# A change to a kernel

A Trainium2 kernel in raw Bass. Each change is traced through the code before it is run; then its result is given, and at the end why.

## The inputs

From the reference program:

~~~python
kernel_name = 'mk_rec_standalone_d1_rec_r8_645f4d'
~~~

The reference program's inputs, by name, type and shape:

~~~text
r_dense_x: float32 [512, 13]
r_sparse_x: int32 [512, 26]
L0_rec_emb: float32 [26, 6250, 128]
L0_rec_bw0: float32 [13, 512]
L0_rec_bb0: float32 [512]
L0_rec_bw1: float32 [512, 256]
L0_rec_bb1: float32 [256]
L0_rec_bw2: float32 [256, 128]
L0_rec_bb2: float32 [128]
L0_rec_tw0: float32 [479, 1024]
L0_rec_tb0: float32 [1024]
L0_rec_tw1: float32 [1024, 1024]
L0_rec_tb1: float32 [1024]
L0_rec_tw2: float32 [1024, 512]
L0_rec_tb2: float32 [512]
L0_rec_tw3: float32 [512, 256]
L0_rec_tb3: float32 [256]
L0_rec_tw4: float32 [256, 1]
L0_rec_tb4: float32 [1]
~~~

## The kernel

This version passes the check below.

~~~python
from contextlib import ExitStack
import numpy as np
import concourse.bass as bass
from concourse import mybir
from concourse.alu_op_type import AluOpType as ALU
F32 = mybir.dt.float32
F32R = mybir.dt.float32r
I32 = mybir.dt.int32
U32 = mybir.dt.uint32
ACT = mybir.ActivationFunctionType
P = 128
BATCH, DENSE = 512, 13
CHUNKS = BATCH // P
TABLES, VOCAB, DIM = 26, 6250, 128
FEATS = TABLES + 1
QUAD = 32
HALVES = 2
HALF = P // HALVES
PER_GATHER = P // HALF
GATHERS = TABLES // PER_GATHER
LOT = 4
LOTS = -(-GATHERS // LOT)
QUADS = P // QUAD
PAIR_COLS = QUAD + FEATS
GROUPS = HALF // QUADS
BANKS = 4
BANK_GROUPS = GROUPS // BANKS
SET = 11
LAST = FEATS - 2 * SET
HOPS = (SET - 1) // 2
SET_COLS = SET - 1
PAIR_TILES = 3
PAIR_ROWS = [SET * SET, 2 * SET * LAST + (LAST - 1) * (LAST - 1), 2 * SET * HOPS]
TILE_ROWS = [PAIR_ROWS[0], PAIR_ROWS[1], PAIR_ROWS[2] + 1]
PINS = [16, 32, 32]
B0, B1, B2 = 512, 256, 128
T0, T1, T2, T3 = 1024, 1024, 512, 256
NB = 512
TOP_ROWS = T1 + T2 + 2 * T3
LO_COLS = 256
SMALL = 8
def pair_order():
    def within(base, flat):
        return base + flat // SET_COLS, base + flat % SET_COLS
    across = [(SET + n, m) for n in range(SET) for m in range(SET)]
    last = [(n, 2 * SET + m) for n in range(2 * SET) for m in range(LAST)]
    last += [(2 * SET + n, 2 * SET + 1 + m) for n in range(LAST - 1) for m in range(LAST - 1)]
    inside = [within(base, n * SET + 1 + h) for base in (0, SET) for n in range(SET_COLS) for h in range(HOPS)]
    inside += [within(base, SET_COLS * SET_COLS + HOPS + h) for base in (0, SET) for h in range(HOPS)]
    return [across, last, inside]
def pair_weights(w, bias):
    out = np.zeros((PAIR_TILES, P, w.shape[1]), w.dtype)
    placed = set()
    for i, rows in enumerate(pair_order()):
        for row, (n, m) in enumerate(rows):
            a, b = max(n, m), min(n, m)
            if a != b and (a, b) not in placed:
                placed.add((a, b))
                out[i, row] = w[DIM + a * (a - 1) // 2 + b]
    assert len(placed) == FEATS * (FEATS - 1) // 2
    out[PAIR_TILES - 1, PAIR_ROWS[PAIR_TILES - 1]] = bias
    return out
def by_partition(w):
    k, n = w.shape
    return np.ascontiguousarray(w.reshape(k // P, P, n).transpose(1, 0, 2).reshape(P, k // P * n))
def flat(ap, offset, dims):
    return bass.AP(tensor=ap.tensor, offset=offset, ap=dims)
def after(eng, sem, count):
    if count > 0:
        eng.wait_ge(sem, count)
def rec_kernel(nc, x_turned, sparse, emb, bw, small, w0_bot, w0_pairs, w1, w2, w3_in, top_rows, scratch, out):
    with ExitStack() as ctx:
        def sb(name, shape, dt=F32, scope=ctx):
            return scope.enter_context(nc.sbuf_tensor(name, shape, dt))
        def sem(name):
            return ctx.enter_context(nc.semaphore(name))
        w0h = sb("w0h", [P, PAIR_TILES, T0], F32R)
        w1h = sb("w1h", [P, T0 // P, T1], F32R)
        w2h = sb("w2h", [P, T1 // P, T2], F32R)
        with ExitStack() as early:
            w0r = sb("w0r", [P, PAIR_TILES, T0], F32, early)
            w1r = sb("w1r", [P, T0 // P, T1], F32, early)
            w2r = sb("w2r", [P, T1 // P, T2], F32, early)
        w0l = sb("w0l", [P, PAIR_TILES, T0], F32R)
        w1l = sb("w1l", [P, T0 // P, T1], F32R)
        w2l = sb("w2l", [P, T1 // P, T2], F32R)
        bot_part = sb("bot_part", [P, CHUNKS - 1, T0])
        small_in = sb("small_in", [P, SMALL])
        c0, c1, c2, bias4 = small_in[:, 0:4], small_in[:, 4:6], small_in[:, 6:7], small_in[0:1, 7:8]
        ident = sb("ident", [P, P])
        botT = sb("botT", [P, BATCH])
        rows = sb("rows", [P, HALVES * GATHERS, DIM])
        featT = sb("featT", [P, HALVES, HALF, QUAD])
        pairs = sb("pairs", [P, PAIR_TILES, P])
        index = sb("index", [P, CHUNKS, HALVES * GATHERS], U32)
        with ExitStack() as early:
            x0T = sb("x0T", [DENSE, BATCH], F32, early)
            h1T = sb("h1T", [P, B1 // P, BATCH], F32, early)
            v0 = sb("v0", [DENSE, B0], F32, early)
        w3h = sb("w3h", [P, T2 // P, T3], F32R)
        with ExitStack() as early:
            w3r = sb("w3r", [P, T2 // P, T3], F32, early)
        w3l = sb("w3l", [P, T2 // P, T3], F32R)
        with ExitStack() as early:
            index_raw = sb("index_raw", [P, CHUNKS, HALVES * GATHERS], I32, early)
            index_tmp = sb("index_tmp", [P, CHUNKS, HALVES * GATHERS], F32, early)
            index_base = sb("index_base", [P, CHUNKS, HALVES * GATHERS], I32, early)
            v1 = sb("v1", [P, B0 // P, B1], F32, early)
            v2 = sb("v2", [P, B1 // P, B2], F32, early)
            h0T = sb("h0T", [P, B0 // P, BATCH], F32, early)
        dots = sb("dots", [P, FEATS, HALF])
        y2h = sb("y2h", [P, T2 // P, P], F32R)
        y2l = sb("y2l", [P, T2 // P, P], F32R)
        top = sb("top", [P, TOP_ROWS])
        bias1, bias2 = top[:, 0:T1], top[:, T1:T1 + T2]
        bias3, w4 = top[:, T1 + T2:T1 + T2 + T3], top[:, T1 + T2 + T3:TOP_ROWS]
        with ExitStack() as early:
            botTh = sb("botTh", [P, BATCH], F32R, early)
            botTl = sb("botTl", [P, BATCH], F32R, early)
        y_evac = sb("y_evac", [P, 2, NB])
        with ExitStack() as early:
            wbh = sb("wbh", [P, T0], F32R, early)
            wbr = sb("wbr", [P, T0], F32, early)
        with ExitStack() as early:
            sb("wbh_again", [P, T0], F32R, early)
            wbl = sb("wbl", [P, T0], F32R, early)
        y_split = sb("y_split", [P, 2, 2, NB], F32R)
        yh, yl = y_split[:, :, 0, :], y_split[:, :, 1, :]
        xh = sb("xh", [P, PAIR_TILES, P], F32R)
        xl = sb("xl", [P, PAIR_TILES, P], F32R)
        ident_r = xl[:, 0, :]
        y3 = y_evac[:, 1, 0:T3]
        y4c = sb("y4c", [P, 1])
        y4 = sb("y4", [1, P])
        def banks(name, n=1):
            return ctx.enter_context(nc.psum_tensor(name, [P, n * NB], F32))[:]
        acc = [banks("acc0"), banks("acc1")]
        turned = [banks("turned0"), banks("turned1")]
        feat = banks("feat", BANKS)
        def feat_bank(j):
            return feat[:, j * NB:(j + 1) * NB]
        def acc_of(c, half):
            return acc[half]
        bottom_banks = acc + [feat_bank(2), feat_bank(3)]
        s_sparse, s_dense, s_small, s_w3, s_top, s_one = map(
            sem, ("sparse_in", "dense_in", "small_in", "w3_in", "top_rows_in", "ones_set"))
        s_v = [sem(f"bottom_weights{i}_in") for i in range(3)]
        s_base, s_ident0, s_ident, s_chain, s_index, s_pad = map(
            sem, ("index_base_set", "ident_zero", "ident_set", "index_chain", "index_ready", "pad_set"))
        s_wh, s_wb, s_wl, s_identr = map(sem, ("weight_hi", "weight_hi_in_psum", "weight_lo_halves", "ident_rounded"))
        s_l0b, s_h0, s_l1b, s_h1, s_l2b, s_bot = map(
            sem, ("bot0_done", "h0_ready", "bot1_done", "h1_ready", "bot2_done", "botT_ready"))
        s_gather = [sem(f"gathered{j}") for j in range(HALVES * LOTS)]
        s_ft, s_fa, s_fd, s_fb = map(sem, ("lot_turned", "lot_copied_act", "lot_copied_dve", "bot_feature_copied"))
        s_z, s_za, s_zd = map(sem, ("dots_done", "dots_copied_act", "dots_copied_dve"))
        s_scr = [sem(f"scratch{h}_written") for h in range(HALVES)]
        s_pin = [[sem(f"half{h}_pairs{i}_in") for i in range(PAIR_TILES)] for h in range(HALVES)]
        s_bh, s_bl, s_pre, s_prea, s_pred = map(
            sem, ("bot_hi", "bot_lo", "bot_part_done", "bot_part_copied_act", "bot_part_copied_dve"))
        s_xhp, s_xlp = map(sem, ("pairs_hi", "pairs_lo"))
        s_l = [sem(f"layer{i}_done") for i in range(4)]
        s_e = [sem(f"layer{i}_copied") for i in range(3)]
        s_t = [sem(f"layer{i}_turned") for i in range(3)]
        s_yh = [sem(f"layer{i}_hi") for i in range(2)]
        s_yl = [sem(f"layer{i}_lo") for i in range(2)]
        s_w3h, s_w3l, s_y2h, s_y2l, s_y3, s_y4c, s_l4, s_y4, s_out = map(
            sem, ("w3_hi", "w3_lo", "y2_hi", "y2_lo", "layer3_copied", "layer4_sum", "layer4_turned", "out_ready",
                  "out_written"))
        def two(w, k):
            return w[:, k:k + 2, :].rearrange("p k n -> p (k n)")
        pieces, sources = [(wbr[:], wbh[:], wbl[:])], [w0_bot]
        for i in range(PAIR_TILES):
            pieces.append((w0r[:, i, :], w0h[:, i, :], w0l[:, i, :]))
            sources.append(w0_pairs[i])
        for k in range(T0 // P):
            pieces.append((w1r[:, k, :], w1h[:, k, :], w1l[:, k, :]))
            sources.append(w1[k * P:(k + 1) * P, :])
        UPPER = len(pieces)
        NEAR = UPPER - 2
        for k in range(0, T1 // P, 2):
            pieces.append((two(w2r, k), two(w2h, k), two(w2l, k)))
            sources.append(w2[:, k * T2:(k + 2) * T2])
        total = len(pieces)
        s_piece = [sem(f"weights{n}_in") for n in range(total)]
        PARTS = 2 * (CHUNKS - 1)
        part_banks = [turned[g % 2] for g in range(PARTS)]
        def bot_part_out(eng, copy, g, done):
            eng.wait_ge(s_pre, g + 1)
            copy(bot_part[:, g // 2, g % 2 * NB:(g % 2 + 1) * NB], part_banks[g]).then_inc(done, 1)
        def layer3_block(c):
            return (feat_bank(0) if c == CHUNKS - 1 else turned[0])[:, 0:T3]
        def y2_half(y2, half):
            return y2[:, 2 * half:2 * half + 2, :].rearrange("p k b -> p (k b)")
        def lot_size(j):
            return min(LOT, GATHERS - LOT * j)
        def lot_out(h, j):
            n = PER_GATHER * lot_size(j)
            at = 1 + PER_GATHER * LOT * j
            return (featT[:, h, :, at:at + n].rearrange("d b n -> d n b"),
                    feat_bank(j)[:, 0:n * HALF].rearrange("d (n b) -> d n b", b=HALF))
        GROUP_COLS = NB // BANK_GROUPS
        def dot_quadrant(h, q):
            at = q * GROUPS
            block_ = feat[QUAD * q:QUAD * q + FEATS, :].rearrange("n (g c) -> n c g", c=GROUP_COLS)
            return dots[HALF * h:HALF * h + FEATS, :, at:at + GROUPS], block_[:, q * FEATS:(q + 1) * FEATS, :]
        def dots_free(eng, c, h):
            after(eng, s_pin[h][0], PINS[0] * c)
            after(eng, s_pin[h][1], PINS[1] * c)
            after(eng, s_scr[h], 32 * c)
        def products(h, n0, ns, m0, ms):
            return dots[HALF * h + n0:HALF * h + n0 + ns, m0:m0 + ms, :]
        def pair_rows(h, i, row, n):
            return pairs[row:row + n, i, h * HALF:(h + 1) * HALF]
        def across_out(eng, c, h):
            eng.wait_ge(s_za, HALVES * c + h + 1)
            eng.wait_ge(s_zd, HALVES * c + h + 1)
            after(eng, s_xlp, PAIR_TILES * c)
            eng.dma_start(pair_rows(h, 0, 0, PAIR_ROWS[0]), products(h, SET, SET, 0, SET)).then_inc(s_pin[h][0], 16)
        FIRST_PACED = 36
        block = ctx.enter_context(nc.Block())
        @block.sync
        def _(sp):
            sp.dma_start(index_raw[:], sparse).then_inc(s_sparse, 16)
            sp.dma_start(x0T[:], x_turned).then_inc(s_dense, 16)
            sp.dma_start(v0[:], bw[0]).then_inc(s_v[0], 16)
            def load_piece(n):
                sp.dma_start(pieces[n][0], sources[n]).then_inc(s_piece[n], 16)
            sp.dma_start(v1[:], bw[1]).then_inc(s_v[1], 16)
            sp.dma_start(v2[:], bw[2]).then_inc(s_v[2], 16)
            for n in range(UPPER):
                load_piece(n)
            def pairs_back(c, h):
                sp.wait_ge(s_za, HALVES * c + h + 1)
                sp.wait_ge(s_zd, HALVES * c + h + 1)
                after(sp, s_pin[h][2], PINS[2] * c)
                for t in range(2):
                    sp.dma_start(scratch[h, t], products(h, t * SET, SET, t * SET, SET_COLS)).then_inc(s_scr[h], 16)
                after(sp, s_xlp, PAIR_TILES * c)
                if (c, h) == (0, 0):
                    sp.wait_ge(s_one, 1)
                both = 2 * SET * LAST
                sp.dma_start(pair_rows(h, 1, 0, both), products(h, 0, 2 * SET, 2 * SET, LAST)).then_inc(s_pin[h][1], 16)
                sp.dma_start(pair_rows(h, 1, both, PAIR_ROWS[1] - both),
                             products(h, 2 * SET, LAST - 1, 2 * SET + 1, LAST - 1)).then_inc(s_pin[h][1], 16)
                sp.wait_ge(s_scr[h], 32 * (c + 1))
                base = h * 2 * SET * SET_COLS
                main = 2 * SET_COLS * HOPS
                sp.dma_start(pair_rows(h, 2, 0, main),
                             flat(scratch, (base + 1) * HALF,
                                  [[SET * HALF, 2 * SET_COLS], [HALF, HOPS], [1, HALF]])).then_inc(s_pin[h][2], 16)
                sp.dma_start(pair_rows(h, 2, main, 2 * HOPS),
                             flat(scratch, (base + SET_COLS * SET_COLS + HOPS) * HALF,
                                  [[SET * SET_COLS * HALF, 2], [HALF, HOPS], [1, HALF]])).then_inc(s_pin[h][2], 16)
            def write_out(c):
                sp.wait_ge(s_y4, c + 1)
                sp.dma_start(flat(out, c * P, [[P, 1], [1, P]]), y4[:]).then_inc(s_out, 16)
            for c in range(CHUNKS):
                for h in range(HALVES):
                    pairs_back(c, h)
                if c == 0:
                    for n in range(UPPER, total):
                        load_piece(n)
                    sp.wait_ge(s_bot, 1)
                    sp.dma_start(w3r[:].rearrange("p k n -> p (k n)"), w3_in).then_inc(s_w3, 16)
                    sp.dma_start(top[:], flat(top_rows, 0, [[0, P], [1, TOP_ROWS]])).then_inc(s_top, 16)
                else:
                    write_out(c - 1)
            write_out(CHUNKS - 1)
            sp.wait_ge(s_out, 16 * CHUNKS)
        @block.gpsimd
        def _(pool):
            for t in range(PER_GATHER):
                pool.iota(index_base[t * HALF:(t + 1) * HALF], pattern=[[0, CHUNKS * HALVES], [PER_GATHER * VOCAB, GATHERS]],
                          base=t * VOCAB, channel_multiplier=0).then_inc(s_base, 1)
            pool.wait_ge(s_base, PER_GATHER)
            pool.memset(ident[:], 0.0).then_inc(s_ident0, 1)
            pool.wait_ge(s_ident0, 1)
            pool.affine_select(out=ident[:], in_=ident[:], compare_op=ALU.not_equal, fill=1.0, base=0,
                               pattern=[[-1, P]], channel_multiplier=1).then_inc(s_ident, 1)
            table = emb.rearrange("t v d -> (t v) d")
            def fill_pace(g):
                if g == 14:
                    pool.wait_ge(s_wb, 6)
                if g == 16:
                    pool.wait_ge(s_h1, B1 // P)
                if g == 18:
                    pool.wait_ge(s_ft, LOTS)
                if g == 20:
                    pool.wait_ge(s_z, 1)
                if g == 24:
                    pool.wait_ge(s_ft, LOTS + 1)
                if g == 26:
                    pool.wait_ge(s_ft, LOTS + 2)
                if g == 29:
                    pool.wait_ge(s_ft, 2 * LOTS)
                if g == 31:
                    pool.wait_ge(s_z, 2)
            def chunk_pace(c, i):
                lots = HALVES * LOTS * (c + 1)
                if c == 0 and i == 1:
                    pool.wait_ge(s_ft, lots + 1)
                if c > 0 and i == 0:
                    pool.wait_ge(s_l[2], 2 * c - 1)
                if c > 0 and i == 1:
                    pool.wait_ge(s_l[2], 2 * c)
                if i == 3:
                    pool.wait_ge(s_l[0], 2 * c + 1)
                if c > 0 and i == 5:
                    pool.wait_ge(s_l[3], c)
                if i == 6:
                    pool.wait_ge(s_t[0], 2 * c + 1)
                if i == 8:
                    pool.wait_ge(s_t[0], 2 * c + 2)
                if i == 10:
                    pool.wait_ge(s_ft, lots + 2)
                if i == 12:
                    pool.wait_ge(s_ft, lots + LOTS)
                if i == 15:
                    pool.wait_ge(s_z, 2 * c + 3)
                if i == 17:
                    pool.wait_ge(s_l[1], 2 * c + 1)
                if i == 18:
                    pool.wait_ge(s_ft, lots + LOTS + 2)
                if i == 19:
                    pool.wait_ge(s_ft, lots + 2 * LOTS)
                if i == 21:
                    pool.wait_ge(s_l[1], 2 * c + 2)
                if i == 22:
                    pool.wait_ge(s_z, 2 * c + 4)
                if i == 24:
                    pool.wait_ge(s_t[1], 2 * c + 2)
            def pace(g):
                if g < FIRST_PACED:
                    fill_pace(g)
                else:
                    chunk_pace((g - FIRST_PACED) // (HALVES * GATHERS), (g - FIRST_PACED) % (HALVES * GATHERS))
            def gather_lot(c, h, j):
                after(pool, s_ft, HALVES * LOTS * (c - 1) + LOTS * h + j + 1)
                for g in range(LOT * j, LOT * j + lot_size(j)):
                    i = h * GATHERS + g
                    pace(c * HALVES * GATHERS + i)
                    pool.indirect_dma_start(
                        rows[:, i, :], None, table,
                        bass.IndirectOffsetOnAxis(ap=index[:, c, i:i + 1], axis=0)).then_inc(s_gather[LOTS * h + j], 16)
            for c in range(CHUNKS):
                for h in range(HALVES):
                    pool.wait_ge(s_index, min(HALVES * c + h, 2) + 1)
                    for j in range(LOTS):
                        gather_lot(c, h, j)
        @block.scalar
        def _(act):
            act.dma_start(small_in[:], small).then_inc(s_small, 16)
            def weight_hi(n):
                raw, hi, _ = pieces[n]
                act.wait_ge(s_piece[n], 16)
                nc.scalar.copy(hi, raw).then_inc(s_wh, 1)
            def feature_lot(c, h, j):
                act.wait_ge(s_ft, LOTS * (HALVES * c + h) + j + 1)
                nc.scalar.copy(*lot_out(h, j)).then_inc(s_fa, 1)
            def dots_out(c, h):
                dots_free(act, c, h)
                act.wait_ge(s_z, HALVES * c + h + 1)
                nc.scalar.copy(*dot_quadrant(h, 0))
                nc.scalar.copy(*dot_quadrant(h, 1)).then_inc(s_za, 1)
                across_out(act, c, h)
            def split_hi(layer, c, half):
                act.wait_ge(s_t[layer], 2 * c + half + 1)
                nc.scalar.activation(yh[:, half, :], turned[half][:], ACT.Relu).then_inc(s_yh[layer], 1)
            def pairs_hi(c, i):
                for h in range(HALVES):
                    act.wait_ge(s_pin[h][i], PINS[i] * (c + 1))
                after(act, s_l[0], 2 * c)
                nc.scalar.copy(xh[0:TILE_ROWS[i], i, :], pairs[0:TILE_ROWS[i], i, :]).then_inc(s_xhp, 1)
            def layer2_out(c, half):
                act.wait_ge(s_t[2], 2 * c + half + 1)
                nc.scalar.activation(y2_half(y2h, half), turned[half][:, 0:T2 // 2], ACT.Relu).then_inc(s_y2h, 1)
            def layer4_out(c):
                act.wait_ge(s_l4, c + 1)
                after(act, s_out, 16 * c)
                nc.scalar.activation(y4[:], turned[1][0:1, 0:P], ACT.Relu,
                                     bias=bias4).then_inc(s_y4, 1)
            def bottom0(o):
                act.wait_ge(s_l0b, o + 1)
                nc.scalar.activation(h0T[:, o, :], bottom_banks[o][:], ACT.Relu,
                                     bias=c0[:, o:o + 1]).then_inc(s_h0, 1)
            def bottom1(o):
                act.wait_ge(s_l1b, o + 1)
                nc.scalar.activation(h1T[:, o, :], turned[o][:], ACT.Relu, bias=c1[:, o:o + 1]).then_inc(s_h1, 1)
            def bottom2():
                act.wait_ge(s_l2b, 1)
                nc.scalar.activation(botT[:], turned[0][:], ACT.Relu, bias=c2).then_inc(s_bot, 1)
            def bottom2_hi():
                act.wait_ge(s_bot, 1)
                nc.scalar.copy(botTh[:], botT[:]).then_inc(s_bh, 1)
            act.wait_ge(s_small, 16)
            for o in range(B0 // P):
                bottom0(o)
            act.wait_ge(s_ident, 1)
            nc.scalar.copy(ident_r, ident[:]).then_inc(s_identr, 1)
            for n in range(0, 5):
                weight_hi(n)
            act.wait_ge(s_pad, 1)
            feature_lot(0, 0, 0)
            for n in range(5, 7):
                weight_hi(n)
            for o in range(B1 // P):
                bottom1(o)
            bottom2()
            feature_lot(0, 0, 2)
            bottom2_hi()
            weight_hi(7)
            dots_out(0, 0)
            weight_hi(8)
            feature_lot(0, 1, 0)
            bot_part_out(act, nc.scalar.copy, 0, s_prea)
            weight_hi(9)
            bot_part_out(act, nc.scalar.copy, 2, s_prea)
            weight_hi(NEAR)
            bot_part_out(act, nc.scalar.copy, PARTS - 2, s_prea)
            feature_lot(0, 1, 2)
            bot_part_out(act, nc.scalar.copy, PARTS - 1, s_prea)
            dots_out(0, 1)
            weight_hi(NEAR + 1)
            def chunk(c):
                end = c == CHUNKS - 1
                pairs_hi(c, 0)
                if c > 0:
                    layer2_out(c - 1, 1)
                pairs_hi(c, 1)
                pairs_hi(c, 2)
                if c == 0:
                    feature_lot(1, 0, 0)
                split_hi(0, c, 0)
                if c > 0:
                    layer4_out(c - 1)
                split_hi(0, c, 1)
                if c > 0 and not end:
                    feature_lot(c + 1, 0, 0)
                if c == 0:
                    weight_hi(UPPER)
                    act.wait_ge(s_w3, 16)
                    nc.scalar.copy(w3h[:], w3r[:]).then_inc(s_w3h, 1)
                if not end:
                    feature_lot(c + 1, 0, 2)
                    if c == 0:
                        weight_hi(UPPER + 1)
                    dots_out(c + 1, 0)
                    if c == 0:
                        weight_hi(UPPER + 2)
                    feature_lot(c + 1, 1, 0)
                    if c == 0:
                        weight_hi(UPPER + 3)
                    feature_lot(c + 1, 1, 2)
                split_hi(1, c, 0)
                if not end:
                    dots_out(c + 1, 1)
                split_hi(1, c, 1)
                layer2_out(c, 0)
            for c in range(CHUNKS):
                chunk(c)
            layer2_out(CHUNKS - 1, 1)
            layer4_out(CHUNKS - 1)
        @block.vector
        def _(dve):
            nc.vector.memset(pairs[96:P, :, :], 1.0).then_inc(s_one, 1)
            dve.wait_ge(s_sparse, 16)
            def indices(n, part):
                raw, tmp = part(index_raw), part(index_tmp)
                nc.vector.tensor_scalar(tmp, raw, 0.0, float(VOCAB), ALU.is_lt, ALU.mult).then_inc(s_chain, 1)
                dve.wait_ge(s_chain, 3 * n + 1)
                nc.vector.tensor_tensor(tmp, tmp, raw, ALU.add).then_inc(s_chain, 1)
                dve.wait_ge(s_chain, 3 * n + 2)
                nc.vector.tensor_scalar(tmp, tmp, 0.0, float(VOCAB - 1), ALU.max, ALU.min).then_inc(s_chain, 1)
                dve.wait_ge(s_base, PER_GATHER)
                dve.wait_ge(s_chain, 3 * n + 3)
                nc.vector.tensor_tensor(part(index), tmp, part(index_base), ALU.add).then_inc(s_index, 1)
            indices(0, lambda t: t[:, 0, 0:GATHERS])
            indices(1, lambda t: t[:, 0, GATHERS:])
            indices(2, lambda t: t[:, 1:, :])
            nc.vector.memset(featT[:, :, :, FEATS:QUAD], 0.0).then_inc(s_pad, 1)
            def weight_lo(n):
                raw_, hi, lo = pieces[n]
                for x in range(2):
                    if n < NEAR:
                        cols = slice(x * NB, (x + 1) * NB)
                        dve.wait_ge(s_wb, 2 * n + x + 1)
                        ins = nc.vector.tensor_tensor(lo[:, cols], raw_[:, cols], acc[x], ALU.subtract)
                    else:
                        dve.wait_ge(s_wh, n + 1)
                        for at in range(x * NB, (x + 1) * NB, LO_COLS):
                            cols = slice(at, at + LO_COLS)
                            ins = nc.vector.tensor_tensor(lo[:, cols], raw_[:, cols], hi[:, cols].bitcast(F32),
                                                          ALU.subtract)
                    ins.then_inc(s_wl, 1)
            def feature_lot(c, h, j):
                dve.wait_ge(s_ft, LOTS * (HALVES * c + h) + j + 1)
                nc.vector.tensor_copy(*lot_out(h, j)).then_inc(s_fd, 1)
            def bot_feature(c, h):
                dve.wait_ge(s_bot, 1)
                at = c * P + h * HALF
                nc.vector.tensor_copy(featT[:, h, :, 0].rearrange("d (g s) -> d s g", s=QUADS),
                                      botT[:, at:at + HALF].rearrange("d (s g) -> d s g", s=QUADS)).then_inc(s_fb, 1)
            def dots_out(c, h):
                dots_free(dve, c, h)
                dve.wait_ge(s_z, HALVES * c + h + 1)
                nc.vector.tensor_copy(*dot_quadrant(h, 2))
                nc.vector.tensor_copy(*dot_quadrant(h, 3)).then_inc(s_zd, 1)
            def pairs_lo(c, i):
                dve.wait_ge(s_xhp, PAIR_TILES * c + i + 1)
                n = TILE_ROWS[i]
                nc.vector.tensor_tensor(xl[0:n, i, :], pairs[0:n, i, :], xh[0:n, i, :].bitcast(F32),
                                        ALU.subtract).then_inc(s_xlp, 1)
            def copy_out(layer, c, half):
                if layer == 2:
                    dve.wait_ge(s_l[2], 2 * c + half + 1)
                    cols = slice(half * T2 // 2, (half + 1) * T2 // 2)
                    nc.vector.tensor_tensor(y_evac[:, 0, cols], acc_of(c, half)[:, cols], bias2[:, cols],
                                            ALU.add).then_inc(s_e[2], 1)
                    return
                dve.wait_ge(s_l[layer], 2 * c + half + 1)
                if layer == 0 and c > 0:
                    ins = nc.vector.tensor_tensor(y_evac[:, half, :], acc_of(c, half)[:],
                                                  bot_part[:, c - 1, half * NB:(half + 1) * NB], ALU.add)
                elif layer == 0:
                    ins = nc.vector.tensor_copy(y_evac[:, half, :], acc_of(c, half)[:])
                else:
                    ins = nc.vector.tensor_tensor(y_evac[:, half, :], acc_of(c, half)[:],
                                                  bias1[:, half * NB:(half + 1) * NB], ALU.add)
                ins.then_inc(s_e[layer], 1)
            def split_lo(layer, c, half):
                dve.wait_ge(s_yh[layer], 2 * c + half + 1)
                nc.vector.scalar_tensor_tensor(out=yl[:, half, :], in0=turned[half][:], scalar=0.0,
                                               in1=yh[:, half, :].bitcast(F32), op0=ALU.max,
                                               op1=ALU.subtract).then_inc(s_yl[layer], 1)
            def w3_lo():
                dve.wait_ge(s_w3h, 1)
                for k in range(T2 // P):
                    ins = nc.vector.tensor_tensor(w3l[:, k, :], w3r[:, k, :], w3h[:, k, :].bitcast(F32), ALU.subtract)
                ins.then_inc(s_w3l, 1)
            def layer2_lo(c, half):
                dve.wait_ge(s_y2h, 2 * c + half + 1)
                nc.vector.scalar_tensor_tensor(out=y2_half(y2l, half), in0=turned[half][:, 0:T2 // 2], scalar=0.0,
                                               in1=y2_half(y2h, half).bitcast(F32), op0=ALU.max,
                                               op1=ALU.subtract).then_inc(s_y2l, 1)
            def layer3_out(c):
                dve.wait_ge(s_l[3], c + 1)
                nc.vector.tensor_tensor(y3, layer3_block(c), bias3, ALU.add).then_inc(s_y3, 1)
                dve.wait_ge(s_y3, c + 1)
                nc.vector.scalar_tensor_tensor(out=y3, in0=y3, scalar=0.0, in1=w4, op0=ALU.max, op1=ALU.mult,
                                               accum_out=y4c[:, 0:1]).then_inc(s_y4c, 1)
            for n in range(0, 3):
                weight_lo(n)
            feature_lot(0, 0, 1)
            weight_lo(3)
            weight_lo(4)
            feature_lot(0, 0, 3)
            bot_feature(0, 0)
            bot_feature(0, 1)
            weight_lo(5)
            dve.wait_ge(s_bh, 1)
            nc.vector.tensor_tensor(botTl[:], botT[:], botTh[:].bitcast(F32), ALU.subtract).then_inc(s_bl, 1)
            dots_out(0, 0)
            weight_lo(6)
            bot_part_out(dve, nc.vector.tensor_copy, 1, s_pred)
            weight_lo(7)
            feature_lot(0, 1, 1)
            weight_lo(8)
            bot_part_out(dve, nc.vector.tensor_copy, 3, s_pred)
            weight_lo(9)
            feature_lot(0, 1, 3)
            dots_out(0, 1)
            weight_lo(NEAR)
            def chunk(c):
                end = c == CHUNKS - 1
                pairs_lo(c, 0)
                if c > 0:
                    copy_out(2, c - 1, 1)
                    layer2_lo(c - 1, 0)
                    layer2_lo(c - 1, 1)
                pairs_lo(c, 1)
                pairs_lo(c, 2)
                copy_out(0, c, 0)
                if c > 0:
                    layer3_out(c - 1)
                if c == 0:
                    weight_lo(NEAR + 1)
                split_lo(0, c, 0)
                copy_out(0, c, 1)
                split_lo(0, c, 1)
                if c == 0:
                    weight_lo(UPPER)
                if not end:
                    feature_lot(c + 1, 0, 1)
                    bot_feature(c + 1, 0)
                    feature_lot(c + 1, 0, 3)
                    bot_feature(c + 1, 1)
                    if c == 0:
                        w3_lo()
                    dots_out(c + 1, 0)
                if c == 0:
                    dve.wait_ge(s_top, 16)
                copy_out(1, c, 0)
                if c == 0:
                    weight_lo(UPPER + 1)
                if not end:
                    feature_lot(c + 1, 1, 1)
                    if c == 0:
                        weight_lo(UPPER + 2)
                    feature_lot(c + 1, 1, 3)
                split_lo(1, c, 0)
                copy_out(1, c, 1)
                if not end:
                    dots_out(c + 1, 1)
                if c == 0:
                    weight_lo(UPPER + 3)
                split_lo(1, c, 1)
                copy_out(2, c, 0)
            for c in range(CHUNKS):
                chunk(c)
            copy_out(2, CHUNKS - 1, 1)
            for half in range(2):
                layer2_lo(CHUNKS - 1, half)
            layer3_out(CHUNKS - 1)
        @block.tensor
        def _(pe):
            def turn_lot(c, h, j):
                half = HALVES * c + h
                pe.wait_ge(s_gather[LOTS * h + j], 16 * lot_size(j) * (c + 1))
                if j == 0:
                    after(pe, s_za, half)
                    after(pe, s_zd, half)
                for i in range(lot_size(j)):
                    ins = nc.tensor.transpose(feat_bank(j)[:, i * P:(i + 1) * P],
                                              rows[:, h * GATHERS + LOT * j + i, :], ident[:])
                ins.then_inc(s_ft, 1)
            def dots_of(c, h):
                half = HALVES * c + h
                pe.wait_ge(s_fa, 2 * half + 2)
                pe.wait_ge(s_fd, 2 * half + 2)
                pe.wait_ge(s_fb, half + 1)
                (sample_pairs if half < HALVES * CHUNKS - 1 else single_samples)(h)
            def sample_pairs(h):
                for g in range(GROUPS):
                    for q in range(0, QUADS, 2):
                        samples = featT[:, h, QUADS * g + q:QUADS * g + q + 2, :]
                        at = g * GROUP_COLS + q * FEATS
                        ins = nc.tensor.matmul(
                            feat[QUAD * q:QUAD * q + PAIR_COLS, at:at + 2 * FEATS].rearrange("n (s m) -> n s m", s=2),
                            samples.rearrange("d s n -> d (s n)")[:, 0:PAIR_COLS], samples[:, :, 0:FEATS],
                            start=True, stop=True)
                ins.then_inc(s_z, 1)
            def single_samples(h):
                for g in range(GROUPS):
                    for q in range(QUADS):
                        sample = featT[:, h, QUADS * g + q, 0:FEATS]
                        at = g * GROUP_COLS + q * FEATS
                        ins = nc.tensor.matmul(feat[QUAD * q:QUAD * q + FEATS, at:at + FEATS], sample, sample,
                                               start=True, stop=True)
                ins.then_inc(s_z, 1)
            def product(dst, ah, al, wh, wl, first, end, lo_ready=None):
                nc.tensor.matmul(dst, ah, wh, start=first, stop=False)
                nc.tensor.matmul(dst, ah, wl, start=False, stop=False)
                if lo_ready is not None:
                    pe.wait_ge(*lo_ready)
                return nc.tensor.matmul(dst, al, wh, start=False, stop=end)
            def bot_times_w0(dst, c, half):
                at, cols = slice(c * P, (c + 1) * P), slice(half * NB, (half + 1) * NB)
                return product(dst[:], botTh[:, at], botTl[:, at], wbh[:, cols], wbl[:, cols], True, c > 0)
            def bot_parts(gs):
                for g in gs:
                    after(pe, s_pred if g % 2 else s_prea, g // 2)
                    bot_times_w0(part_banks[g], g // 2 + 1, g % 2).then_inc(s_pre, 1)
            def keep_going(bank, times):
                for _ in range(times):
                    nc.tensor.matmul(bank[:], wbh[:, 0:P], wbh[:, 0:NB], start=True, stop=True)
            def hi_back(n):
                if n == 0:
                    pe.wait_ge(s_identr, 1)
                    pe.wait_ge(s_h0, 2)
                pe.wait_ge(s_wh, n + 1)
                for x in range(2):
                    after(pe, s_wl, 2 * (n - 1) + x + 1)
                    nc.tensor.matmul(acc[x], ident_r, pieces[n][1][:, x * NB:(x + 1) * NB],
                                     start=True, stop=True).then_inc(s_wb, 1)
            def layer0(c, half, k, end=False):
                if half == 0:
                    pe.wait_ge(s_xhp, PAIR_TILES * c + k + 1)
                if (c, half) == (0, 0):
                    pe.wait_ge(s_wl, 2 * (k + 2))
                lo_ready = (s_xlp, PAIR_TILES * c + k + 1) if half == 0 else None
                n = TILE_ROWS[k]
                cols = slice(half * NB, (half + 1) * NB)
                ins = product(acc_of(c, half)[:], xh[0:n, k, :], xl[0:n, k, :], w0h[0:n, k, cols], w0l[0:n, k, cols],
                              k == 0 and c > 0, end, lo_ready)
                if end:
                    ins.then_inc(s_l[0], 1)
            def layer1(c, half, k, lo_ready=None):
                if (c, half) == (0, 0):
                    pe.wait_ge(s_wl, 2 * (1 + PAIR_TILES + k + 1))
                cols = slice(half * NB, (half + 1) * NB)
                src, at = k // 4, slice((k % 4) * P, (k % 4 + 1) * P)
                ins = product(acc_of(c, half)[:], yh[:, src, at], yl[:, src, at], w1h[:, k, cols], w1l[:, k, cols],
                              k == 0, k == T0 // P - 1, lo_ready)
                if k == T0 // P - 1:
                    ins.then_inc(s_l[1], 1)
            def layer2(c, half, ks, lo_ready=None):
                cols = slice(half * T2 // 2, (half + 1) * T2 // 2)
                for k in ks:
                    if c == 0:
                        pe.wait_ge(s_wl, 2 * (UPPER + k // 2 + 1))
                    src, at = k // 4, slice((k % 4) * P, (k % 4 + 1) * P)
                    ins = product(acc_of(c, half)[:, cols], yh[:, src, at], yl[:, src, at],
                                  w2h[:, k, cols], w2l[:, k, cols], k == 0, k == T1 // P - 1, lo_ready)
                    lo_ready = None
                    if k == T1 // P - 1:
                        ins.then_inc(s_l[2], 1)
            def turn(layer, c, half):
                pe.wait_ge(s_e[layer], 2 * c + half + 1)
                if layer == 0 and c == 0 and half == 0:
                    pe.wait_ge(s_prea, PARTS // 2 + 1)
                    pe.wait_ge(s_pred, PARTS // 2 - 1)
                elif layer == 0 and half == 0:
                    after(pe, s_y3, c)
                elif layer == 0:
                    after(pe, s_y4, c)
                for i in range(NB // P):
                    ins = nc.tensor.transpose(turned[half][:, i * P:(i + 1) * P],
                                              y_evac[:, half, i * P:(i + 1) * P], ident[:])
                ins.then_inc(s_t[layer], 1)
            def hi_ready(layer, c, half):
                pe.wait_ge(s_yh[layer], 2 * c + half + 1)
                return s_yl[layer], 2 * c + half + 1
            def turn2(c, half):
                pe.wait_ge(s_e[2], 2 * c + half + 1)
                for i in range(2):
                    at = (2 * half + i) * P
                    ins = nc.tensor.transpose(turned[half][:, i * P:(i + 1) * P],
                                              y_evac[:, 0, at:at + P], ident[:])
                ins.then_inc(s_t[2], 1)
            def layer3_hi(c, half):
                pe.wait_ge(s_y2h, 2 * c + half + 1)
                for k in range(2 * half, 2 * half + 2):
                    nc.tensor.matmul(layer3_block(c), y2h[:, k, :], w3h[:, k, :], start=(k == 0), stop=False)
                    nc.tensor.matmul(layer3_block(c), y2h[:, k, :], w3l[:, k, :], start=False, stop=False)
            def layer3_lo(c, half):
                pe.wait_ge(s_y2l, 2 * c + half + 1)
                for k in range(2 * half, 2 * half + 2):
                    ins = nc.tensor.matmul(layer3_block(c), y2l[:, k, :], w3h[:, k, :], start=False,
                                           stop=(k == T2 // P - 1))
                if half == 1:
                    ins.then_inc(s_l[3], 1)
            def layer3(c):
                if c == 0:
                    pe.wait_ge(s_w3l, 1)
                if c == CHUNKS - 1:
                    layer3_hi(c, 0)
                    turn2(c, 1)
                else:
                    pe.wait_ge(s_y2l, 2 * c + 1)
                    layer3_hi(c, 0)
                layer3_lo(c, 0)
                layer3_hi(c, 1)
                layer3_lo(c, 1)
            def layer4(c):
                pe.wait_ge(s_y4c, c + 1)
                nc.tensor.transpose(turned[1][0:1, 0:P], y4c[:, 0:1], ident[:]).then_inc(s_l4, 1)
            pe.wait_ge(s_dense, 16)
            pe.wait_ge(s_v[0], 16)
            for o in range(B0 // P):
                nc.tensor.matmul(bottom_banks[o][:], v0[:, o * P:(o + 1) * P], x0T[:], start=True,
                                 stop=True).then_inc(s_l0b, 1)
            pe.wait_ge(s_v[1], 16)
            for k in range(B0 // P):
                pe.wait_ge(s_h0, k + 1)
                for o in range(B1 // P):
                    ins = nc.tensor.matmul(turned[o][:], v1[:, k, o * P:(o + 1) * P], h0T[:, k, :],
                                           start=(k == 0), stop=(k == B0 // P - 1))
                    if k == B0 // P - 1:
                        ins.then_inc(s_l1b, 1)
                if k < 3:
                    hi_back(k)
                if k == 1:
                    pe.wait_ge(s_h0, B0 // P)
                    turn_lot(0, 0, 0)
            turn_lot(0, 0, 1)
            hi_back(3)
            pe.wait_ge(s_v[2], 16)
            for k in range(B1 // P):
                pe.wait_ge(s_h1, k + 1)
                ins = nc.tensor.matmul(turned[0][:], v2[:, k, :], h1T[:, k, :], start=(k == 0),
                                       stop=(k == B1 // P - 1))
            ins.then_inc(s_l2b, 1)
            hi_back(4)
            turn_lot(0, 0, 2)
            turn_lot(0, 0, 3)
            hi_back(5)
            dots_of(0, 0)
            hi_back(6)
            pe.wait_ge(s_bh, 1)
            pe.wait_ge(s_bl, 1)
            bot_parts(range(0, 1))
            turn_lot(0, 1, 0)
            bot_parts(range(1, 2))
            hi_back(7)
            turn_lot(0, 1, 1)
            hi_back(8)
            bot_parts(range(2, 4))
            hi_back(9)
            bot_parts(range(4, 6))
            turn_lot(0, 1, 2)
            turn_lot(0, 1, 3)
            pe.wait_ge(s_wl, 2 * (NEAR - 1) + 1)
            keep_going(acc[0], 3)
            dots_of(0, 1)
            for half in range(2):
                pe.wait_ge(s_wl, 2 * (NEAR - 1) + half + 1)
                bot_times_w0(acc_of(0, half), 0, half)
            pe.wait_ge(s_prea, PARTS // 2)
            keep_going(turned[0], 8)
            turn_lot(1, 0, 0)
            def chunk(c):
                end = c == CHUNKS - 1
                layer0(c, 0, 0)
                if c > 0:
                    turn2(c - 1, 1)
                layer0(c, 1, 0)
                if c > 0:
                    layer3(c - 1)
                layer0(c, 0, 1)
                layer0(c, 0, 2, end=True)
                layer0(c, 1, 1)
                turn(0, c, 0)
                if c > 0:
                    layer4(c - 1)
                layer0(c, 1, 2, end=True)
                layer1(c, 0, 0, hi_ready(0, c, 0))
                layer1(c, 0, 1)
                turn(0, c, 1)
                layer1(c, 0, 2)
                if not end:
                    if c > 0:
                        turn_lot(c + 1, 0, 0)
                    turn_lot(c + 1, 0, 1)
                layer1(c, 0, 3)
                layer1(c, 1, 0)
                if not end:
                    turn_lot(c + 1, 0, 2)
                    turn_lot(c + 1, 0, 3)
                layer1(c, 1, 1)
                layer1(c, 1, 2)
                layer1(c, 1, 3)
                layer1(c, 0, 4, hi_ready(0, c, 1))
                layer1(c, 0, 5)
                if not end:
                    dots_of(c + 1, 0)
                layer1(c, 0, 6)
                layer1(c, 0, 7)
                layer1(c, 1, 4)
                if not end:
                    turn_lot(c + 1, 1, 0)
                    turn_lot(c + 1, 1, 1)
                layer1(c, 1, 5)
                turn(1, c, 0)
                if not end:
                    turn_lot(c + 1, 1, 2)
                    turn_lot(c + 1, 1, 3)
                layer1(c, 1, 6)
                layer1(c, 1, 7)
                if not end:
                    dots_of(c + 1, 1)
                layer2(c, 0, range(0, 2), hi_ready(1, c, 0))
                turn(1, c, 1)
                layer2(c, 0, range(2, 4))
                layer2(c, 1, range(0, 4))
                layer2(c, 0, range(4, 8), hi_ready(1, c, 1))
                layer2(c, 1, range(4, 6))
                turn2(c, 0)
                layer2(c, 1, range(6, 8))
            for c in range(CHUNKS):
                chunk(c)
            layer3(CHUNKS - 1)
            layer4(CHUNKS - 1)
def kernel(**inputs):
    import concourse.bacc as bacc
    from concourse.bass_utils import run_bass_kernel_spmd as run
    nc = bacc.Bacc("TRN2", target_bir_lowering=False, num_devices=1)
    bw = [np.ascontiguousarray(inputs["L0_rec_bw%d" % i]) for i in range(3)]
    bb = [np.ascontiguousarray(inputs["L0_rec_bb%d" % i]) for i in range(3)]
    tw = [np.ascontiguousarray(inputs["L0_rec_tw%d" % i]) for i in range(5)]
    tb = [np.ascontiguousarray(inputs["L0_rec_tb%d" % i]) for i in range(5)]
    sparse = np.ascontiguousarray(inputs["r_sparse_x"])
    small = np.zeros((P, SMALL), np.float32)
    for at, column in ((0, bb[0]), (4, bb[1]), (6, bb[2])):
        small[:, at:at + column.size // P] = column.reshape(-1, P).T
    small[:, 7] = tb[4][0]
    arrays = {
        "in_x_turned": np.ascontiguousarray(np.asarray(inputs["r_dense_x"]).T),
        "in_sparse": np.ascontiguousarray(
            sparse.reshape(CHUNKS, HALVES, QUADS, GROUPS, GATHERS, PER_GATHER).transpose(5, 3, 2, 0, 1, 4)
            .reshape(P, CHUNKS * HALVES * GATHERS)),
        "in_emb": np.ascontiguousarray(inputs["L0_rec_emb"]),
        "in_bw0": bw[0], "in_bw1": by_partition(bw[1]), "in_bw2": by_partition(bw[2]),
        "in_small": small,
        "in_w0_bot": np.ascontiguousarray(tw[0][0:DIM]), "in_w0_pairs": pair_weights(tw[0], tb[0]),
        "in_w1": tw[1], "in_w2": by_partition(tw[2]), "in_w3": by_partition(tw[3]),
        "in_top_rows": np.concatenate([tb[1], tb[2], tb[3], tw[4].reshape(-1)]),
    }
    aps = {}
    for name, a in arrays.items():
        aps[name] = nc.dram_tensor(name, a.shape, mybir.dt.from_np(a.dtype), kind="ExternalInput").ap()
    scratch = nc.dram_tensor("pair_scratch", (HALVES, 2, SET, SET_COLS, HALF), F32, kind="Internal").ap()
    out = nc.dram_tensor("out_y", (BATCH, 1), F32, kind="ExternalOutput").ap()
    rec_kernel(nc, aps["in_x_turned"], aps["in_sparse"], aps["in_emb"], [aps["in_bw%d" % i] for i in range(3)],
               aps["in_small"], aps["in_w0_bot"], aps["in_w0_pairs"], aps["in_w1"], aps["in_w2"], aps["in_w3"],
               aps["in_top_rows"], scratch, out)
    result = run(nc, [arrays], core_ids=[0])
    return result.results[0]["out_y"]
~~~

## The check

Each version is built for the chip and then run in the instruction-level simulator with its race detector on. The run must end, and the outputs must be finite and agree with the reference within bounds. A version can fail by a data race, a semaphore race, a deadlock, NaN or inf, wrong values, a read of memory that it has not written, or a refusal by the build. The simulator fills memory that was never written with NaN and refuses most reads of bytes that still belong to an earlier tile.

## Change 1, to the kernel above

~~~diff
--- before.py
+++ after.py
@@ -450,8 +450,10 @@
                     feature_lot(c + 1, 1, 0)
                     if c == 0:
                         weight_hi(UPPER + 3)
+                        split_hi(1, c, 0)
                     feature_lot(c + 1, 1, 2)
-                split_hi(1, c, 0)
+                if c > 0:
+                    split_hi(1, c, 0)
                 if not end:
                     dots_out(c + 1, 1)
                 split_hi(1, c, 1)
@@ -604,15 +606,20 @@
                     weight_lo(UPPER + 1)
                 if not end:
                     feature_lot(c + 1, 1, 1)
-                    if c == 0:
-                        weight_lo(UPPER + 2)
+                if c == 0:
+                    split_lo(1, c, 0)
+                    copy_out(1, c, 1)
+                    weight_lo(UPPER + 2)
                     feature_lot(c + 1, 1, 3)
-                split_lo(1, c, 0)
-                copy_out(1, c, 1)
-                if not end:
+                    weight_lo(UPPER + 3)
                     dots_out(c + 1, 1)
-                if c == 0:
-                    weight_lo(UPPER + 3)
+                else:
+                    if not end:
+                        feature_lot(c + 1, 1, 3)
+                    split_lo(1, c, 0)
+                    copy_out(1, c, 1)
+                    if not end:
+                        dots_out(c + 1, 1)
                 split_lo(1, c, 1)
                 copy_out(2, c, 0)
             for c in range(CHUNKS):
@@ -861,17 +868,29 @@
                     turn_lot(c + 1, 1, 1)
                 layer1(c, 1, 5)
                 turn(1, c, 0)
-                if not end:
+                if c == 0:
+                    layer1(c, 1, 6)
+                    layer1(c, 1, 7)
+                    layer2(c, 0, range(0, 2), hi_ready(1, c, 0))
                     turn_lot(c + 1, 1, 2)
+                    layer2(c, 0, range(2, 4))
                     turn_lot(c + 1, 1, 3)
-                layer1(c, 1, 6)
-                layer1(c, 1, 7)
-                if not end:
+                    layer2(c, 1, range(0, 2))
                     dots_of(c + 1, 1)
-                layer2(c, 0, range(0, 2), hi_ready(1, c, 0))
-                turn(1, c, 1)
-                layer2(c, 0, range(2, 4))
-                layer2(c, 1, range(0, 4))
+                    turn(1, c, 1)
+                    layer2(c, 1, range(2, 4))
+                else:
+                    if not end:
+                        turn_lot(c + 1, 1, 2)
+                        turn_lot(c + 1, 1, 3)
+                    layer1(c, 1, 6)
+                    layer1(c, 1, 7)
+                    if not end:
+                        dots_of(c + 1, 1)
+                    layer2(c, 0, range(0, 2), hi_ready(1, c, 0))
+                    turn(1, c, 1)
+                    layer2(c, 0, range(2, 4))
+                    layer2(c, 1, range(0, 4))
                 layer2(c, 0, range(4, 8), hi_ready(1, c, 1))
                 layer2(c, 1, range(4, 6))
                 turn2(c, 0)
~~~

### Trace

1. The hunks in order.
 - ACT `chunk`, c=0: `split_hi(1, 0, 0)` moves ahead of `feature_lot(1, 1, 2)`. It touches `turned[0]`, `yh` half 0, `s_t[1]`, `s_yh[1]`.
 - ACT, c>0: `split_hi(1, c, 0)` keeps its place.
 - DVE, c=0: the order becomes `weight_lo(UPPER+1)`, `feature_lot(1,1,1)`, `split_lo(1,0,0)`, `copy_out(1,0,1)`, `weight_lo(UPPER+2)`, `feature_lot(1,1,3)`, `weight_lo(UPPER+3)`, `dots_out(1,1)`, `split_lo(1,0,1)`. It touches `yl`, `acc[1]`, `y_evac[:,1]`, `s_yl[1]`, `s_e[1]`, `s_wl`, `s_fd`, `s_zd`.
 - DVE, c>0: same order as before.
 - PE, c=0: `layer1(0,1,6)` and `(0,1,7)`, `layer2(0,0,0:2)`, `turn_lot(1,1,2)`, `layer2(0,0,2:4)`, `turn_lot(1,1,3)`, `layer2(0,1,0:2)`, `dots_of(1,1)`, `turn(1,0,1)`, `layer2(0,1,2:4)`. It touches both `acc` banks, `turned[1]`, `feat`, `s_ft`, `s_z`, `s_t[1]`, `s_l[1]`.
 - PE, c>0: same order as before.

2. Constants. `pieces` holds 1 + 3 + 8 = 12 entries at `UPPER = len(pieces)`, so UPPER=12, NEAR=10, and total=16. Each `weight_lo` raises `s_wl` by 2. GATHERS=13 and lots hold 4, 4, 4, 1, so each half raises `s_ft` by 4. After chunk 0's eight lots, chunk 1's half 1 brings `s_ft` to 13, 14, 15, 16.

3. ACT: does the early `split_hi(1,0,0)` wait on something behind it? It needs `s_t[1]` >= 1, set by `turn(1,0,0)`. That needs `s_e[1]` >= 1 from `copy_out(1,0,0)`, which needs `s_l[1]` >= 1 from `layer1(0,0,7)`. On PE, ahead of that turn, `dots_of(1,0)` needs lots of chunk 1 half 0, all copied earlier on ACT and DVE. `turn_lot(1,1,0)` needs `s_za` and `s_zd` >= 3, from `dots_out(1,0)`, also earlier on both engines. No cycle.

4. Does the early write of `yh` half 0 overrun a reader? Layer 1 reads half 0 through `src = k // 4` = 0, for k=0..3; the last such use is `layer1(0,1,3)`, ahead of `turn(1,0,0)` on PE. The Trainium skill's TensorE page says matmuls start and complete in program order, so `s_t[1]` = 1 implies that those reads have ended. The same holds for `yl` half 0, written after `s_yh[1]` >= 1. Half 1 is rewritten only after `turn(1,0,1)`, which still follows `layer1(0,1,7)`. Closed.

5. Can chunk 0 deadlock in the new order?
 - PE at `layer2(0,0,0:2)` needs `s_yh[1]` >= 1, `s_wl` >= 2*(12+0+1) = 26, `s_yl[1]` >= 1. DVE reaches `split_lo(1,0,0)` after `feature_lot(1,1,1)`, whose `s_ft` >= 14 comes from `turn_lot(1,1,1)`, already issued. `s_wl` = 28 by then.
 - `turn_lot(1,1,2)` uses global gathers 47..50, paced indices 11..14: index 12 waits `s_ft` >= 8+4 = 12, already met.
 - `turn_lot(1,1,3)` uses gather 51, paced index 15: `s_z` >= 3, set by `dots_of(1,0)`. Met.
 - `copy_out(1,0,1)` waits `s_l[1]` >= 2, from `layer1(0,1,7)`, which precedes layer 2 on PE.
 - `feature_lot(1,1,3)` waits `s_ft` >= 16, raised before `dots_of(1,1)`. `dots_of(1,1)` needs `s_fa` >= 8 and `s_fd` >= 8: ACT's `feature_lot(1,1,2)` and DVE's `feature_lot(1,1,3)` come ahead of any wait for `s_z` >= 4.
 - `weight_lo(UPPER+2)` and `(UPPER+3)` wait `s_wh` 15 and 16; ACT issues those conversions before `split_hi(1,0,0)`.
 No cycle appears.

6. Is `acc[0]` free when `layer2(0,0,0)` starts? Layer 1 half 0 lies in the whole bank until `copy_out(1,0,0)` has read it. `turn(1,0,0)` begins with `pe.wait_ge(s_e[layer], 2 * c + half + 1)`, i.e. `s_e[1]` >= 1, and it stands ahead of `layer2(0,0,0:2)`. Closed by that wait.

7. Is `acc[1]` free when `layer2(0,1,0:2)` starts? The reader is DVE's `copy_out(1,0,1)`: `tensor_tensor(y_evac[:, half, :], acc_of(c, half)[:], bias1...)`, all 512 columns of `acc[1]`, after `s_l[1]` >= 2. It signals `s_e[1]` = 2. The writer is `product(acc_of(c, half)[:, cols], ...)` with half=1, columns 256:512 of the same bank, `start` true at k=0. In the old order `turn(1,c,1)`, with its wait for `s_e[1]` >= 2, stood before every `layer2(c,1,...)`. Now `turn(1, c, 1)` stands after `layer2(c, 1, range(0, 2))`.

8. Does some other wait carry that order? Every PE wait between `layer1(0,1,7)` and `layer2(0,1,0)` is checked against DVE's place.
 - `s_yh[1]` >= 1: from ACT; the ACT copy waits only on `turn(1,0,0)`.
 - `s_wl` >= 26, then >= 28 for `layer2(0,0,2:4)` (2*(12+1+1)). The 28th increment is `weight_lo(UPPER+1)`, ahead of `split_lo(1,0,0)` and `copy_out(1,0,1)` on DVE.
 - `s_yl[1]` >= 1: set by `split_lo(1,0,0)`, the instruction directly before `copy_out(1,0,1)`. It says nothing of the copy.
 - `s_gather` for lots 2 and 3: pool's pacing there is `s_ft` >= 12 and `s_z` >= 3, and the lots' reuse waits are `s_ft` >= 7 and 8. None comes from that copy.
 - `layer2(0,1,0:2)` itself: `s_wl` >= 26 only, and no `lo_ready`.
 `dots_of(1,1)`, whose `s_fd` >= 8 would imply DVE has passed the copy in its queue, comes after the two products. So nothing orders the read before the write.

9. Could the delay make it harmless? DVE starts the copy right after `split_lo`, while PE still has the low product of k=0, then k=1, 2, 3 and two lots of transposes to run. The copy may well end first in time, but that is timing only. It is a write after read on `acc[1]` columns 256:512 with no semaphore path, and also two engines on one bank. The Trainium skill's PSUM page tells authors to guard PSUM by bank with semaphores, since the hardware neither arbitrates nor stalls.

10. The rest, briefly. `layer2(0,1,2:4)` follows `turn(1,0,1)` and is safe. `turn(1,0,1)` writes `turned[1]`, last read by the layer 0 split, whose result `layer1(0,0,4)` waited for. `dots_of(1,1)` overwrites `feat` after `s_fa` and `s_fd` show all lots copied. Accumulation groups of the two halves lie in different banks, so their interleaving clears no bits of each other. For c>0, `turn(1,c,1)` still precedes `layer2(c,1,...)`.

11. Weighing. No deadlock, illegal operand or new allocation was found. One fault remains, present by construction on every schedule as a missing order: PE's `layer2(0,1,0:2)` writes `acc[1]` before PE has waited for `s_e[1]` >= 2. With the race detector on, the forecast is a data race on `acc[1]` between `copy_out(1,0,1)` and the first layer 2 matmuls of half 1. Finite, correct values on a lucky schedule would not remove it.

Verdict before the run: it fails with a data race (chance of passing: 4 in 100).

### Result

The version failed with a data race.

~~~text
PsumBankConflict: PSUM bank conflict (core 0): PE WRITE(acc1) and the earlier DVE READ(acc1) both use PSUM bank 1, partitions 0-31, and nothing orders them: the earlier instruction is DVE instruction #84 and engine PE is only synchronized with DVE instructions through #83.
Prior Instruction I-1000 : DVE TensorTensor wait:S[layer1_done]>=2 out=[dt.float32@y_evac_set+512:[[1024, 128], [1, 512]]] in=[dt.float32@acc1_set:[[512, 128], [1, 512]], dt.float32@top_set+512:[[2048, 128], [1, 512]]] op=AluOpType.add  update:S[layer1_copied]++1
Current Instruction I-1609 :  PE Matmult wait:S[weight_lo_halves]>=26 out=[dt.float32@acc1_set+256:[[512, 128], [1, 256]]] in=[dt.float32r@w2h_set+256:[[4096, 128], [1, 256]], dt.float32r@y_split_set:[[2048, 128], [1, 128]]] start_tensor_calc=True stop_tensor_calc=False tile_size=(128, 128) tile_position=(0, 0) 
~~~

## Trying a fix

Steps 7 and 8 found this fault: I-1609 is the first product of `layer2(0,1,0:2)`, and I-1000, DVE #84, is `copy_out(1,0,1)`, whose read of `acc1` PE never waited for. PE must see `s_e[1]` reach 2 first.

~~~diff
--- before.py
+++ after.py
@@ -876,4 +876,5 @@
                     layer2(c, 0, range(2, 4))
                     turn_lot(c + 1, 1, 3)
+                    pe.wait_ge(s_e[1], 2 * c + 2)
                     layer2(c, 1, range(0, 2))
                     dots_of(c + 1, 1)
~~~

The wait orders the read of `acc1` before every layer 2 write there. The copy needs only `s_l[1]` at 2, and DVE ahead of it needs only lots and products that PE issues earlier, so no cycle forms. The next `s_e[1]` increment belongs to chunk 1, behind this wait. The moved transposes, feature copies and remaining `weight_lo` calls keep their guards; a second fault hidden by the first is the main risk, and a small one. Chance of passing: 93 in 100.

The patched version passed the check.

The run confirms that `pe.wait_ge(s_e[1], 2 * c + 2)` clears the check without a deadlock; the patched version was not run on a chip. It cures the fault and gives up only the overlap of the copy with the first two half 1 products. Moving `turn(1, c, 1)` ahead of them would also serve. The forecast's "needs only lots and products that PE issues earlier" is false: DVE also needs ACT's `s_wh` and `s_yh[1]`.

## Why change 1 failed

Before the change, `turn(1, c, 1)` stood ahead of every `layer2(c, 1, ...)`, and its `pe.wait_ge(s_e[layer], 2 * c + half + 1)` ordered the copy first. The rule that two engines on one bank and quadrant must be ordered comes from the message and the Trainium skill's PSUM page.

On a chip the results could be wrong (not run): that page says the hardware does not arbitrate, raises `PSUM_COLLISION` and returns wrong read data, and a late copy could read layer 2 sums. With lucky timing the copy ends first.

The trace in hindsight. The forecast before the first run was right. Step 8 decided it by listing the PE waits between `layer1(0,1,7)` and the first half 1 product of layer 2, and by noting that `s_yl[1]` comes from the instruction directly before the copy. Its numbers recount: 2*(12+0+1) = 26 and 2*(12+1+1) = 28. So do those of step 5: gathers 47 to 50 paced at 11 to 14, and gather 51 at 15. Step 9's view that the copy may end first stays a matter of timing, not run. The passing run bears out step 5's finding of no deadlock for the patched version, which keeps this order and adds one wait.

To carry over. When a write to a PSUM bank is moved ahead of an instruction that waits, check whether that wait was the one ordering the bank's last reader; a semaphore raised by the reader engine's preceding instruction does not cover the read.
